# A change to a kernel

A Trainium2 kernel in raw Bass. Each change is traced through the code before it is run; then its result is given, and at the end why.

## The inputs

From the reference program:

~~~python
kernel_name = 'mk_vit_tower_d1_tok_img768_r4_8af5f6'
~~~

The reference program's inputs, by name, type and shape:

~~~text
x: float32 [32, 3, 96, 96]
L0_tok_proj_w: float32 [192, 768]
L0_tok_proj_b: float32 [192]
L0_attn_ww1: float32 [2304, 192]
L0_attn_ww2: float32 [192, 768]
L0_attn_bb2: float32 [192]
L0_attn_sx1: float32 []
L0_attn_zx1: float32 []
L0_attn_sw1: float32 []
L0_attn_zw1: float32 []
L0_attn_sq: float32 []
L0_attn_zq: float32 []
L0_attn_sk: float32 []
L0_attn_zk: float32 []
L0_attn_sa: float32 []
L0_attn_za: float32 []
L0_attn_sv: float32 []
L0_attn_zv: float32 []
L0_attn_sx2: float32 []
L0_attn_zx2: float32 []
L0_attn_sw2: float32 []
L0_attn_zw2: float32 []
L0_ffn_Wg: float32 [192, 4]
L0_ffn_bg: float32 [4]
L0_ffn_W1: float32 [4, 192, 768]
L0_ffn_b1: float32 [4, 768]
L0_ffn_W2: float32 [4, 768, 192]
L0_ffn_b2: float32 [4, 192]
~~~

## The kernel

This version passes the check below. Parts that the changes do not touch are left out, as marked.

~~~python
from contextlib import ExitStack
import concourse.bass as bass
from concourse import mybir
F32 = mybir.dt.float32
BF16 = mybir.dt.bfloat16
F16 = mybir.dt.float16
I16 = mybir.dt.int16
I32 = mybir.dt.int32
U32 = mybir.dt.uint32
ALU = mybir.AluOpType
ACT = mybir.ActivationFunctionType
AX = mybir.AxisListType
P = 128
ROUND = 1.5 * 2.0 ** 23
QMAX = 15.0
EPS = 1e-5
WSCALE = 64.0
YB = 4
NCONST = 3 + 4 + 3 + 4 + 12
X1, W1Q, QQ, KQ, AQ, VQ, X2, W2Q = range(8)
def vit_kernel(nc, patches_d, proj_w_d, proj_b_d, quant_d, ww1_d, ww2_d, bb2_d,
               gate_w_d, gate_b_d, w1_d, b1_d, w2_d, b2_d, out_d):
    _, TT, KE, _ = patches_d.shape
    T = TT * P
    E = proj_w_d.shape[2]
    EC = E // 2
    TAIL = E - P
    NTOK = 36
    IMGS = T // NTOK
    PAIRS = IMGS // 2
    HEADS, DH = 12, 64
    INNER = HEADS * DH
    HB = INNER // P
    _, NEXP, HM = b1_d.shape
    HID = HM * P
    CH = 288
    CI = CH // NTOK
    CHUNKS = T // CH
    PPC = PAIRS // CHUNKS
    HT = HEADS * NTOK
    TRI = 3
    TR = TRI * NTOK
    TRIS = HEADS // TRI
    G3 = HEADS // (2 * TRI)
    SG = 2 * TRIS
    SLOT_TILES = (T + NEXP * (P - 1)) // P
    SLOTS = SLOT_TILES * P
    PICKED = 2
    ROW = 2 * E + 4
    QG, VG = HB // 2, PPC
    with ExitStack() as ctx:
        def sb(name, shape, dt=F32):
            return ctx.enter_context(nc.sbuf_tensor(name, shape, dt))
        def sem(name):
            return ctx.enter_context(nc.semaphore(name))
        def psum(name, shape):
            return ctx.enter_context(nc.psum_tensor(name, shape, F32))
# ... lines 58 to 66 left out
        up_bank = [lin_bank[i // 2][:, i % 2] for i in range(4)]
        slotT_bank = [score_bank[:], probT_bank[:]]
        down_bank = [head_bank[:, 0], head_bank[:, 1]]
        patches = sb("patches", [P, TT, KE, P])
# ... lines 71 to 80 left out
        zr = sb("zr", [P, 8])
        lo = sb("lo", [P, 8])
        hi = sb("hi", [P, 8])
        fac = sb("fac", [P, 8])
        sxw, rq, rk, rv, cexp, ro, so, tmp = (fac[:, i:i + 1] for i in range(8))
        ident = sb("ident", [P, P])
        identb = sb("identb", [P, P], BF16)
        identh = sb("identh", [P, P], F16)
        before = sb("before", [P, P], BF16)
        ones = sb("ones", [P, P], BF16)
        row = sb("row", [P, TT, ROW])
        row16 = row[:].rearrange("p t n -> p (t n)").bitcast(F16).rearrange("p (t n) -> p t n", t=TT)
        blank = sb("blank", [P, ROW])
        stats = sb("stats", [P, 2, 6])
# ... lines 95 to 103 left out
        QROW = G3 * CI * 4 * TR
# ... lines 105 to 109 left out
        VB = 2 * PPC - 1
# ... lines 111 to 115 left out
        dif = sb("dif", [P, 2, SG * NTOK])
        ex = sb("ex", [P, 2, SG * NTOK])
        aint = sb("aint", [P, 2, SG * NTOK], I16)
        aq = sb("aq", [P, 2, SG * NTOK], BF16)
        aT = sb("aT", [P, 2, HT], BF16)
        oint = sb("oint", [P, 2, HB, 4 * NTOK], I16)
        oT = sb("oT", [P, HB, T], BF16)
        xn = sb("xn", [P, 2, E])
        xnT = sb("xnT", [EC, 2, 2, P])
        gate_w = sb("gate_w", [EC, 2, NEXP])
        gate_b = sb("gate_b", [P, NEXP])
        prio = sb("prio", [P, NEXP])
        earlier = sb("earlier", [P, NEXP, NEXP])
        tile_no = sb("tile_no", [P, SLOT_TILES])
        logit = sb("logit", [P, TT, NEXP])
        isbest = sb("isbest", [P, TT, NEXP])
        best = sb("best", [P, TT])
        onehot = sb("onehot", [P, TT + 1, NEXP], BF16)
        ntile = sb("ntile", [P, NEXP])
        first = sb("first", [P, NEXP])
        prod = sb("prod", [P, NEXP, NEXP])
        place = sb("place", [P, TT, NEXP])
        slot = sb("slot", [P, TT], I32)
        started = sb("started", [P, SLOT_TILES, NEXP])
        expert = sb("expert", [P, SLOT_TILES], I32)
        expert_f = sb("expert_f", [P, SLOT_TILES])
        slot_f = sb("slot_f", [P, TT])
        b1 = sb("b1", [P, NEXP, HM])
        b2 = sb("b2", [P, NEXP, E])
        w1 = sb("w1", [P, NEXP, 2, 2, HID], F16)
        w2 = early[:].bitcast(F16).rearrange("p (e m s n) -> p e m s n", e=NEXP, s=2, m=HM)
        warm = sb("warm", [1, 1])
        flat = patches[:].rearrange("p t k n -> p (t k n)")
        w1f = flat[:, 0:NEXP * 2 * HID].rearrange("p (e c n) -> p e c n", e=NEXP, c=2)
        w2f = flat[:, 0:NEXP * 2 * HID].rearrange("p (e n) -> p e n", e=NEXP)[:, :, 0:HM * E].rearrange(
            "p e (m n) -> p e m n", m=HM)
        nx = SLOT_TILES * ROW
        xs = flat[:, 0:nx].rearrange("p (j n) -> p j n", n=ROW)
        xs16 = flat[:, 0:nx].bitcast(F16).rearrange("p (j n) -> p j n", n=2 * ROW)
        late = q[:].rearrange("p b n -> p (b n)").bitcast(F32)
        gs = late[:, 0:2 * HID].bitcast(F16).rearrange("p (b s m n) -> p b s m n", b=2, s=2, m=HM)
        x0 = 2 * HID
        xT = late[:, x0:x0 + 3 * 3 * P // 2].bitcast(F16).rearrange("p (b s n) -> p b s n", b=3, s=3)
        y0 = x0 + 3 * 3 * P // 2
        yo = late[:, y0:y0 + YB * E].rearrange("p (b n) -> p b n", b=YB)
        hres = late[:, y0 + YB * E:y0 + (YB + 2) * E].rearrange("p (b n) -> p b n", b=2)
        g0 = y0 + (YB + 2) * E
        g = late[:, g0:g0 + 2 * HID].rearrange("p (b m n) -> p b m n", b=2, m=HM)
        p0 = g0 + 2 * HID
        picked = late[:, p0:p0 + PICKED * TT * P // 2].bitcast(F16).rearrange("p (j t n) -> p j t n", j=PICKED, t=TT)
        slot_int, slot_no = dif[:, 0, 0:PICKED * P].bitcast(I32), dif[:, 1, 0:PICKED * P]
        slots_d = nc.dram_tensor("slots", (SLOTS, ROW), F32).ap()
        (quant_in, proj_in, bias_in, bb2_in, ww1_in, ww2_in, gate_in, w1_in, b12_in, blank_out,
         scattered) = map(sem, (
             "quant_in", "proj_in", "bias_in", "bb2_in", "ww1_in", "ww2_in", "gate_in", "w1_in", "b12_in",
             "blank_out", "scattered"))
        stored = [sem(f"stored{b}") for b in range(YB)]
        w2_in = [sem(f"w2_in{e}") for e in range(NEXP)]
        patch_in = [sem(f"patch_in{t}") for t in range(TT)]
        xs_in = [sem(f"xs_in{j}") for j in range(SLOT_TILES)]
        pool_step, ident_ok, pad_ok, qpad_ok, blank_ok, const_ok, setup, scales_ok, psum_clear = map(sem, (
            "pool_step", "ident_ok", "pad_ok", "qpad_ok", "blank_ok", "const_ok", "setup", "scales_ok", "psum_clear"))
        w_int, w_quant, emb_ps, h_ok, stat_ok, aggr_ok, var_ok, rstd_ok, rscale_ok, norm_ok, xq_ok = map(sem, (
            "w_int", "w_quant", "emb_ps", "h_ok", "stat_ok", "aggr_ok", "var_ok", "rstd_ok", "rscale_ok",
            "norm_ok", "xq_ok"))
        hb_ok, xqT_ps, xqT_ok = map(sem, ("hb_ok", "xqT_ps", "xqT_ok"))
        lin_ps, lin_int, q_ok, k_ok, v_ok = map(sem, ("lin_ps", "lin_int", "q_ok", "k_ok", "v_ok"))
        s_ps, mx_ok, dif_ok, ex_ok, den_ok, dens_ok, rden_ok, aint_ok, aq_ok = map(sem, (
            "s_ps", "mx_ok", "dif_ok", "ex_ok", "den_ok", "dens_ok", "rden_ok", "aint_ok", "aq_ok"))
        aT_ps, aT_ok, o_ps, o_int, o_ok = map(sem, ("aT_ps", "aT_ok", "o_ps", "o_int", "o_ok"))
        pr_ps, h2_ok, xn_ok, xhi_ok, xlo_ok, xnT_ps, xnT_ok, gate_ps = map(sem, (
            "pr_ps", "h2_ok", "xn_ok", "xhi_ok", "xlo_ok", "xnT_ps", "xnT_ok", "gate_ps"))
        wscaled, whi_ok, wlo_ok, route, onehot_ok, count_ps, slot_ok, expert_ok, picked_ok, slot_no_ok = map(sem, (
            "wscaled", "whi_ok", "wlo_ok", "route", "onehot_ok", "count_ps", "slot_ok", "expert_ok", "picked_ok", "slot_no_ok"))
        slotT_ps, slotT_ok, up_ps, g_ok, ghi_ok, glo_ok, down_ps, res_ok, y_ok = map(sem, (
            "slotT_ps", "slotT_ok", "up_ps", "g_ok", "ghi_ok", "glo_ok", "down_ps", "res_ok", "y_ok"))
        STEPS = PAIRS + 7
        def lin_groups(i):
            if i == -1:
                return [("q", 0, n) for n in range(QG)] + [("k", 0, n) for n in range(QG)]
            out = []
            c, r = divmod(i, PPC)
            if i < 2:
                out += [("v", 0, n) for n in range(i * VG // 2, (i + 1) * VG // 2)]
            if c + 1 < CHUNKS:
                if r == 0:
                    out += [("q", c + 1, n) for n in range(QG)]
                if r == 1:
                    out += [("k", c + 1, n) for n in range(QG)]
                if r >= 2:
                    out += [("v", c + 1, n) for n in range((r - 2) * VG // 2, (r - 1) * VG // 2)]
            return out
        def tiles_at(i, delay):
            return [t for t in range(TT) if i - delay == 4 + min(2 * t, PAIRS - 2)]
        lin_no, lin_order = {}, []
        for i in range(-1, STEPS):
            for x in lin_groups(i):
                lin_no[x] = len(lin_order)
                lin_order.append(x)
        SPLITS = [(1, e, c) for e in range(NEXP) for c in range(2)] + [(2, e, c) for e in range(NEXP) for c in range(2)]
        EARLY = 2 * NEXP
        def split_views(n):
            which, e, c = SPLITS[n]
            if which == 1:
                return w1f[:, e, c], w1[:, e, 0, c], w1[:, e, 1, c]
            ms = slice(c * HM // 2, (c + 1) * HM // 2)
            return w2f[:, e, ms], w2[:, e, ms, 0], w2[:, e, ms, 1]
        def lists_after(j):
            if j < PICKED - 1:
                return []
            return range(PICKED if j == PICKED - 1 else j + 2, min(j + 3, SLOT_TILES))
        WCH = [(s, c) for s in range(3) for c in range(2)] + [(3, c) for c in range(2)]
        def weight_views(n):
            s, c = WCH[n]
            if s < 3:
                cols = slice(s * INNER, (s + 1) * INNER)
                return W1Q, ww1[:, c, cols], wint[0:EC, n % 2], ww1q[:, c, cols]
            ms = slice(c * HB // 2, (c + 1) * HB // 2)
            return W2Q, ww2[:, ms], wint[:, n % 2, 0:HB // 2 * E].rearrange("p (m n) -> p m n", n=E), ww2q[:, ms]
        def load_experts(engine):
            return nc.values_load_multi_w_load_instructions(expert[0:1, :], engines=[engine], min_val=0, max_val=NEXP - 1,
                                                            skip_runtime_bounds_check_because=(
                                                                "between one and all experts have started at a tile"))[1]
        def groups(x):
            return x.rearrange("p (h n) -> p h n", n=NTOK)
        block = ctx.enter_context(nc.Block())
        @block.sync
        def _(sp):
            sp.dma_start(quant[:], quant_d.partition_broadcast(P)).then_inc(quant_in, 16)
            sp.dma_start(proj_w[:], proj_w_d).then_inc(proj_in, 16)
            for t in range(TT):
                sp.dma_start(patches[:, t], patches_d[:, t]).then_inc(patch_in[t], 16)
                if t == 0:
                    sp.dma_start(proj_b[:], proj_b_d.partition_broadcast(P)).then_inc(bias_in, 16)
# ... lines 250 to 255 left out
            sp.wait_ge(emb_ps, TT)
            sp.dma_start(w1f[:, :, 0], w1_d[0:P]).then_inc(w1_in, 16)
            for half in range(2):
                sp.dma_start(w1f[half * TAIL:(half + 1) * TAIL, :, 1], w1_d[P:E]).then_inc(w1_in, 16)
            sp.dma_start(b1[:], b1_d).then_inc(b12_in, 16)
            sp.dma_start(b2[:], b2_d.rearrange("e n -> (e n)").partition_broadcast(P)).then_inc(b12_in, 16)
# ... lines 262 to 264 left out
            for e in range(NEXP):
                sp.wait_ge(wlo_ok, 2 * e + 2)
                sp.dma_start(w2f[:, e], w2_d[:, e]).then_inc(w2_in[e], 16)
            sp.wait_ge(wlo_ok, len(SPLITS))
            sp.wait_ge(scattered, 16 * TT)
            for j in [PICKED] + [j for j in range(SLOT_TILES) if j != PICKED]:
                sp.dma_start(xs[:, j], slots_d[j * P:(j + 1) * P, :]).then_inc(xs_in[j], 16)
        @block.gpsimd
        def _(pool):
            gp = nc.gpsimd
            steps = [0]
            def step(ins):
                steps[0] += 1
                ins.then_inc(pool_step, 1)
                pool.wait_ge(pool_step, steps[0])
            step(gp.memset(ident[:], 0.0))
            step(gp.affine_select(out=ident[:], in_=ident[:], compare_op=ALU.not_equal, fill=1.0, base=0,
                                  pattern=[[-1, P]], channel_multiplier=1))
            gp.tensor_copy(identb[:], ident[:]).then_inc(ident_ok, 1)
            gp.tensor_copy(identh[:], ident[:]).then_inc(ident_ok, 1)
            gp.memset(nhalf[:], -0.5).then_inc(ident_ok, 1)
            gp.memset(xqT[:], 0.0).then_inc(pad_ok, 1)
            gp.memset(q[:].rearrange("p b n -> p (b n)").bitcast(U32), 0).then_inc(qpad_ok, 1)
            pool.wait_ge(ident_ok, 3)
            for t in range(TT):
                pool.wait_ge(var_ok, t + 1)
                gp.tensor_tensor(rstd[:, t:t + 1], veps[:, t:t + 1], nhalf[:], ALU.pow).then_inc(rstd_ok, 1)
            pool.wait_ge(bb2_in, 16)
            for t in range(TT):
                pool.wait_ge(norm_ok, t + 1)
                gp.tensor_tensor(row[:, t, 0:E], row[:, t, 0:E], bb2[:], ALU.add).then_inc(hb_ok, 1)
            step(gp.memset(blank[:, 0:2 * E], 0.0))
            gp.iota(blank[:, 2 * E:ROW].bitcast(I32), pattern=[[0, 4]], base=T, channel_multiplier=1).then_inc(blank_ok, 1)
            gp.iota(row[:, :, 2 * E:ROW].bitcast(I32), pattern=[[P, TT], [0, 4]], base=0,
                    channel_multiplier=1).then_inc(blank_ok, 1)
            step(gp.memset(before[:], 1.0))
            gp.affine_select(out=before[:], in_=before[:], compare_op=ALU.is_gt, fill=0.0, base=0,
                             pattern=[[1, P]], channel_multiplier=-1).then_inc(const_ok, 1)
            gp.memset(ones[:], 1.0).then_inc(const_ok, 1)
            gp.memset(onehot[:, TT], 0.0).then_inc(const_ok, 1)
            for e in range(NEXP):
                gp.memset(prio[:, e:e + 1], float(NEXP - e)).then_inc(const_ok, 1)
                if e:
                    gp.memset(earlier[:, e, 0:e], 1.0).then_inc(const_ok, 1)
                gp.memset(earlier[:, e, e:], 0.0).then_inc(const_ok, 1)
            for j in range(SLOT_TILES):
                gp.memset(tile_no[:, j:j + 1], float(j)).then_inc(const_ok, 1)
            def split(n):
                w, whi, wlo = split_views(n)
                gp.tensor_scalar(w, w, WSCALE, None, ALU.mult).then_inc(wscaled, 1)
                pool.wait_ge(wscaled, n + 1)
                gp.tensor_copy(whi, w).then_inc(whi_ok, 1)
                pool.wait_ge(whi_ok, n + 1)
                gp.tensor_tensor(wlo, w, whi, ALU.subtract).then_inc(wlo_ok, 1)
            pool.wait_ge(w1_in, 48)
            split(0)
            split(1)
            for t in range(TT):
                if t + 2 < EARLY:
                    split(t + 2)
                pool.wait_ge(var_ok, TT + t + 1)
                gp.tensor_tensor(rstd[:, t:t + 1], veps[:, t:t + 1], nhalf[:], ALU.pow).then_inc(rstd_ok, 1)
            pool.wait_ge(ex_ok, PAIRS)
            step(gp.iota(slot_int, pattern=[[1, PICKED * P]], base=0, channel_multiplier=0))
            gp.tensor_copy(slot_no, slot_int).then_inc(slot_no_ok, 1)
            pool.wait_ge(blank_out, 16 * SLOT_TILES)
            pool.wait_ge(xlo_ok, TT)
            pool.wait_ge(xhi_ok, TT)
            pool.wait_ge(slot_ok, 1)
            for t in range(TT):
                gp.indirect_dma_start(out=slots_d, out_offset=bass.IndirectOffsetOnAxis(ap=slot[:, t:t + 1], axis=0),
                                      in_=row[:, t, :], in_offset=None,
                                      bounds_check=SLOTS - 1, oob_is_err=False).then_inc(scattered, 16)
            for j in range(SLOT_TILES):
                pool.wait_ge(y_ok, j + 1)
                gp.indirect_dma_start(out=out_d, out_offset=bass.IndirectOffsetOnAxis(
                                          ap=xs[:, j, 2 * E:2 * E + 1].bitcast(I32), axis=0),
                                      in_=yo[:, j % YB, :], in_offset=None,
                                      bounds_check=T - 1, oob_is_err=False).then_inc(stored[j % YB], 16)
            for b in range(YB):
                pool.wait_ge(stored[b], 16 * (SLOT_TILES // YB))
        @block.scalar
        def _(act):
            a = nc.scalar
            def weights(n):
                s, w, wi, _ = weight_views(n)
                if n >= 2:
                    act.wait_ge(w_quant, n - 1)
                a.activation(wi, w, ACT.Copy, scale=inv[0:w.shape[0], s:s + 1]).then_inc(w_int, 1)
            def tokens_T(c):
                act.wait_ge(xqT_ps, c + 1)
                off = c * CH % P
                a.copy(xqT[:, :, c * CI:(c + 1) * CI, 0:NTOK],
                       xqT_bank[:, :, off:off + CH].rearrange("p c (i n) -> p c i n", n=NTOK)).then_inc(xqT_ok, 1)
            def linear(x):
                kind, c, n = x
                j = lin_no[x]
                bank = lin_bank[j % 2]
                act.wait_ge(lin_ps, j + 1)
                if kind == "v":
# ... lines 365 to 367 left out
                    if p >= 2:
                        act.wait_ge(v_ok, p - 1)
                    a.activation(vint[:, p % 2].rearrange("p (s n) -> p s n", s=2), bank[:, :, 0:INNER // 2],
                                 ACT.Copy, scale=rv).then_inc(lin_int, 1)
                    return
                m = 2 * n
                if kind == "k":
                    m += HB
                if c >= 1 and n == 0:
                    act.wait_ge(q_ok if kind == "q" else k_ok, 4 * c if kind == "q" else c)
                a.activation(qkint[:, m:m + 2], bank[:, :, 0:CH], ACT.Copy,
                             scale=rq if kind == "q" else rk).then_inc(lin_int, 1)
            def split_high(n):
                act.wait_ge(w2_in[SPLITS[n][1]], 16)
                w, whi, _ = split_views(n)
                a.activation(whi, w, ACT.Copy, scale=WSCALE).then_inc(whi_ok, 1)
            act.wait_ge(scales_ok, 1)
            act.wait_ge(ww1_in, 16)
# ... lines 386 to 399 left out
            for i in range(STEPS):
# ... lines 401 to 411 left out
                if 0 <= p < PAIRS:
# ... lines 413 to 416 left out
                    for hp in range(2):
                        rows = slice(DH * hp, DH * hp + DH)
                        a.activation(dst[rows].rearrange("p m (r n) -> p r m n", r=2),
                                     head_bank[rows, :, 0:HT].rearrange("p r (m h n) -> p r m h n", m=HB, h=2)[:, :, :, hp],
                                     ACT.Copy, scale=ro[rows]).then_inc(o_int, 1)
                for x in lin_groups(i)[1:]:
                    linear(x)
# ... lines 424 to 439 left out
            a.activation(warm[:], nhalf[0:1], ACT.Gelu)
            for n in range(EARLY, len(SPLITS)):
                split_high(n)
            act.wait_ge(b12_in, 32)
            act.wait_ge(expert_ok, 1)
            experts = load_experts(mybir.EngineType.Activation)
            for j, e in enumerate(experts):
                for m in range(HM):
                    n = j * HM + m
# ... lines 449 to 451 left out
                    a.activation(g[:, j % 2, m], up_bank[n % 4][:, 0:P], ACT.Gelu, scale=1.0 / WSCALE,
                                 bias=b1[:, bass.ds(e, 1), m]).then_inc(g_ok, 1)
        @block.vector
        def _(dve):
            d = nc.vector
            steps = [0]
            def step(ins):
                steps[0] += 1
                ins.then_inc(setup, 1)
                dve.wait_ge(setup, steps[0])
            def mul(out, x, y):
                step(d.tensor_tensor(out, x, y, ALU.mult))
# ... lines 464 to 466 left out
            step(d.reciprocal(inv[:], scl))
            step(d.tensor_scalar(zr[:], zero, ROUND, ROUND, ALU.add, ALU.subtract))
            step(d.tensor_scalar(lo[:], zr[:], -1.0, None, ALU.mult))
            step(d.tensor_scalar(hi[:], zr[:], -1.0, QMAX, ALU.mult, ALU.add))
            mul(sxw, scl[:, X1:X1 + 1], scl[:, W1Q:W1Q + 1])
            mul(rq, sxw, inv[:, QQ:QQ + 1])
# ... lines 473 to 480 left out
            def clip(out, x, s, n=P, base=0):
                return d.tensor_scalar(out, x, lo[base:base + n, s:s + 1], hi[base:base + n, s:s + 1],
                                       ALU.max, ALU.min)
            def weights(n):
                s, w, wi, wq = weight_views(n)
                dve.wait_ge(w_int, n + 1)
                clip(wq, wi, s, w.shape[0]).then_inc(w_quant, 1)
            def moments(t, n):
                d.bn_stats(stats[:, n % 2], row[:, t, 0:E]).then_inc(stat_ok, 1)
            def variance(t, n):
                dve.wait_ge(stat_ok, n + 1)
                d.bn_aggr(mv[:, t], stats[:, n % 2]).then_inc(aggr_ok, 1)
            def guard(t, n):
                dve.wait_ge(aggr_ok, n + 1)
                d.tensor_scalar(veps[:, t:t + 1], mv[:, t, 1:2], EPS, None, ALU.add).then_inc(var_ok, 1)
            def token_scale(t):
                dve.wait_ge(rstd_ok, t + 1)
                d.tensor_tensor(rscale[:, t:t + 1], rstd[:, t:t + 1], inv[:, X1:X1 + 1], ALU.mult).then_inc(rscale_ok, 1)
            def round_tokens(t):
                dve.wait_ge(rscale_ok, t + 1)
                d.tensor_scalar(xint[:, t % 2], row[:, t, 0:E], mv[:, t, 0:1], rscale[:, t:t + 1],
                                ALU.subtract, ALU.mult).then_inc(norm_ok, 1)
            def clip_tokens(t):
                dve.wait_ge(norm_ok, t + 1)
                clip(xq[:, t], xint[:, t % 2], X1).then_inc(xq_ok, 1)
            def linear(x):
                kind, c, n = x
                dve.wait_ge(lin_int, lin_no[x] + 1)
                if kind == "q":
# ... lines 510 to 513 left out
                    for g in range(G3):
                        for upper in range(2):
                            rows = slice(DH * upper, DH * upper + DH)
                            clip(q_slots[rows, c % 2, g, :, upper:upper + 11:5], qkint[rows, TRI * g:TRI * (g + 1)].rearrange(
                                     "p t (i n) -> p i t n", n=NTOK), QQ, DH, DH * upper).then_inc(q_ok, 1)
                elif kind == "k":
                    if c >= 2:
                        dve.wait_ge(s_ps, (c - 1) * PPC)
                    clip(k[:, c % 2], qkint[:, HB:2 * HB], KQ).then_inc(k_ok, 1)
                else:
                    p = c * PPC + n
                    if p >= VB:
                        dve.wait_ge(o_ps, p - VB + 1)
                    clip(v[:, p % VB], vint[:, p % 2], VQ).then_inc(v_ok, 1)
            def clips_of(i):
                return [x for x in lin_groups(i) if x[0] == "v" or x[2] == QG - 1]
            def split_low(n):
                w, whi, wlo = split_views(n)
                dve.wait_ge(whi_ok, n + 1)
                d.scalar_tensor_tensor(wlo, w, WSCALE, whi, ALU.mult, ALU.subtract).then_inc(wlo_ok, 1)
            for t in range(TT):
                dve.wait_ge(emb_ps, t + 1)
# ... lines 536 to 559 left out
            for i in range(STEPS):
# ... lines 561 to 571 left out
                if new:
# ... lines 573 to 575 left out
                    d.tensor_tensor(groups(dif[0:TR, b]), groups(score_bank[0:TR, 0:SG * NTOK]),
                                    mx[0:TR, b].unsqueeze(2).to_broadcast([TR, SG, NTOK]),
                                    ALU.subtract).then_inc(dif_ok, 1)
                for t in tiles_at(i, 1):
                    dve.wait_ge(hb_ok, t + 1)
# ... lines 581 to 587 left out
                if old:
                    dve.wait_ge(den_ok, p + 1)
                    d.tensor_scalar(dens[0:TR, ob], den[0:TR, ob], scl[0:TR, AQ:AQ + 1], None,
                                    ALU.mult).then_inc(dens_ok, 1)
                clipped = clips_of(i - 1) if i else []
                values = [x for x in clipped if x[0] == "v"]
                for x in values[:1]:
# ... lines 595 to 613 left out
                for t in tiles_at(i, 3):
                    dve.wait_ge(xhi_ok, t + 1)
                    d.tensor_tensor(row16[:, t, 3 * E:4 * E], xn[:, t % 2], row16[:, t, 2 * E:3 * E],
                                    ALU.subtract).then_inc(xlo_ok, 1)
                for t in tiles_at(i, 1):
                    variance(t, TT + t)
# ... lines 620 to 624 left out
                for t in tiles_at(i, 2):
# ... lines 626 to 629 left out
                    d.tensor_scalar(xn[:, t % 2], row[:, t, 0:E], mv[:, t, 0:1], rstd[:, t:t + 1],
                                    ALU.subtract, ALU.mult).then_inc(xn_ok, 1)
            routed = [0]
            def rstep(ins):
                routed[0] += 1
                ins.then_inc(route, 1)
                dve.wait_ge(route, routed[0])
            def each_expert(x, n=TT):
                return x.unsqueeze(2).to_broadcast([P, n, NEXP])
            def each_tile(x, n=TT):
                return x.unsqueeze(1).to_broadcast([P, n, NEXP])
            dve.wait_ge(gate_in, 32)
            dve.wait_ge(const_ok, NCONST)
# ... lines 643 to 648 left out
            rstep(d.tensor_reduce(best[:], logit[:], AX.X, ALU.max))
            d.tensor_tensor(onehot[:, 0:TT], logit[:], each_expert(best[:]), ALU.is_equal).then_inc(onehot_ok, 1)
            dve.wait_ge(onehot_ok, 1)
            dve.wait_ge(count_ps, 1)
            counts = lin_bank[0][:, 0, 0:(TT + 1) * NEXP].rearrange("p (t e) -> p t e", e=NEXP)
            rstep(d.tensor_scalar(ntile[:], counts[:, TT], 1.0 / P, (P - 1) / 2 / P, ALU.mult, ALU.add))
            rstep(d.tensor_scalar(ntile[:], ntile[:], ROUND, ROUND, ALU.add, ALU.subtract))
            rstep(d.tensor_tensor(prod[:], earlier[:], each_tile(ntile[:], NEXP), ALU.mult))
            rstep(d.tensor_reduce(first[:], prod[:], AX.X, ALU.add))
            rstep(d.scalar_tensor_tensor(place[:], each_tile(first[:]), float(P), counts[:, 0:TT], ALU.mult, ALU.add))
            rstep(d.tensor_tensor(place[:], place[:], onehot[:, 0:TT], ALU.mult))
            rstep(d.tensor_reduce(slot_f[:], place[:], AX.X, ALU.add))
            d.tensor_copy(slot[:], slot_f[:]).then_inc(slot_ok, 1)
            rstep(d.tensor_tensor(started[:], each_expert(tile_no[:], SLOT_TILES), each_tile(first[:], SLOT_TILES),
                                  ALU.is_ge))
            rstep(d.tensor_reduce(expert_f[:], started[:], AX.X, ALU.add))
            d.tensor_scalar(expert[:], expert_f[:], -1.0, None, ALU.add).then_inc(expert_ok, 1)
            def pick(j):
                for t in range(TT):
                    d.tensor_scalar(picked[:, j, t], slot_no[:, j * P:(j + 1) * P], slot_f[:, t:t + 1], None,
                                    ALU.is_equal).then_inc(picked_ok, 1)
            dve.wait_ge(slot_no_ok, 1)
            for j in range(PICKED):
                pick(j)
            def slots_T(j):
                dve.wait_ge(slotT_ps, j + 1)
                if j >= 3:
                    dve.wait_ge(up_ps, (j - 2) * HM)
                bank = slotT_bank[j % 2]
                bank = bank[:, 0:3 * P] if j < PICKED else bank[:, 0:3 * P // 2].bitcast(F16)
                d.tensor_copy(xT[:, j % 3], bank.rearrange("p (s n) -> p s n", s=3)).then_inc(slotT_ok, 1)
            rest = len(SPLITS) - EARLY
            for j in range(PICKED):
                for n in range(j * rest // PICKED, (j + 1) * rest // PICKED):
                    split_low(EARLY + n)
                slots_T(j)
            def finish(j):
                e = experts[j]
                if j < PICKED:
                    dve.wait_ge(xs_in[j], 16)
                d.tensor_tensor(hres[:, j % 2], xs[:, j, 0:E], b2[:, bass.ds(e, 1), :].rearrange("p e n -> p (e n)"),
                                ALU.add).then_inc(res_ok, 1)
                dve.wait_ge(res_ok, 2 * j + 1)
                dve.wait_ge(down_ps, j + 1)
                d.scalar_tensor_tensor(hres[:, j % 2], down_bank[j % 2][:, E:2 * E], 1.0 / WSCALE, hres[:, j % 2],
                                       ALU.mult, ALU.add).then_inc(res_ok, 1)
                dve.wait_ge(res_ok, 2 * j + 2)
                if j >= YB:
                    dve.wait_ge(stored[j % YB], 16 * (j // YB))
                d.scalar_tensor_tensor(yo[:, j % YB], down_bank[j % 2][:, 0:E], 1.0 / WSCALE, hres[:, j % 2],
                                       ALU.mult, ALU.add).then_inc(y_ok, 1)
            dve.wait_ge(expert_ok, 1)
            experts = load_experts(mybir.EngineType.DVE)
            dve.wait_ge(b12_in, 32)
            for j in range(SLOT_TILES):
                if j == PICKED - 1:
                    slots_T(PICKED)
                for half in range(2):
                    ms = slice(half * HM // 2, (half + 1) * HM // 2)
                    dve.wait_ge(g_ok, j * HM + ms.stop)
                    if j >= 2 and half == 0:
# ... lines 710 to 712 left out
                    d.tensor_tensor(gs[:, j % 2, 1, ms], g[:, j % 2, ms], gs[:, j % 2, 0, ms],
                                    ALU.subtract).then_inc(glo_ok, 1)
                for n in lists_after(j):
                    if n > PICKED:
                        slots_T(n)
                if j >= 1:
# ... lines 719 to 721 left out
        def _(pe):
            mm = nc.tensor.matmul
            def embed(t):
                pe.wait_ge(patch_in[t], 16)
                if t >= 3:
                    pe.wait_ge(h_ok, t - 2)
                for kc in range(KE):
                    last = mm(emb_bank[t % 3][:, 0:E], patches[:, t, kc], proj_w[:, kc], start=kc == 0, stop=kc == KE - 1)
                last.then_inc(emb_ps, 1)
            def tokens_T(c):
                pe.wait_ge(xq_ok, c * CH // P + 3)
                if c >= 1:
                    pe.wait_ge(xqT_ok, c)
                for x in range(3):
                    t = c * CH // P + x
                    for h in range(2):
                        last = nc.tensor.transpose(xqT_bank[:, h, x * P:(x + 1) * P], xq[:, t, h * EC:(h + 1) * EC], identb[:])
                last.then_inc(xqT_ps, 1)
            def linear(x):
                kind, c, n = x
                j = lin_no[x]
                bank = lin_bank[j % 2]
                if j >= 2:
                    pe.wait_ge(lin_int, j - 1)
# ... lines 746 to 748 left out
                for half in range(2):
                    for kc in range(2):
                        if kind == "v":
                            p, w0 = c * PPC + n, 2 * INNER + half * INNER // 2
                            last = mm(bank[:, half, 0:INNER // 2], xqT[:, kc, 2 * p:2 * p + 2, :].rearrange("p i n -> p (i n)"),
                                      ww1q[:, kc, w0:w0 + INNER // 2], start=kc == 0, stop=kc == 1)
                        else:
                            m = 2 * n + half + (HB if kind == "k" else 0)
                            last = mm(bank[:, half, 0:CH], ww1q[:, kc, m * P:(m + 1) * P],
                                      xqT[:, kc, c * CI:(c + 1) * CI, 0:NTOK], start=kc == 0, stop=kc == 1)
                last.then_inc(lin_ps, 1)
            def scores(p):
# ... lines 761 to 764 left out
                for par in range(2):
                    i = 2 * r + par
                    cols = slice(i * NTOK, (i + 1) * NTOK)
                    for g in range(G3):
                        for tri in range(2):
                            s0 = ((par * G3 + g) * 2 + tri) * NTOK
                            for x in range(2):
                                part = 2 * tri + x
                                q0 = (g * CI + i) * 4 * TR + part * TR
                                last = mm(score_bank[:, s0:s0 + NTOK], q[:, c % 2, q0:q0 + P],
                                          k[:, c % 2, TRI * g + tri + x, cols], start=x == 0, stop=x == 1)
# ... lines 776 to 790 left out
            def attend(p):
# ... lines 792 to 795 left out
                for m in range(HB):
                    for hp in range(2):
                        for par in range(2):
                            rows = slice(64 * par, 64 * par + NTOK)
                            h = 2 * m + hp
                            last = mm(head_bank[:, par, h * NTOK:(h + 1) * NTOK],
                                      v[rows, p % VB, m * P:(m + 1) * P],
                                      aT[rows, p % 2, h * NTOK:(h + 1) * NTOK], start=True, stop=True)
                last.then_inc(o_ps, 1)
            def project(t):
                if 1 <= t < TT - 1:
                    pe.wait_ge(h2_ok, t)
                if t == TT - 1:
                    pe.wait_ge(lin_int, len(lin_order))
                pe.wait_ge(dif_ok, min(5 + 2 * t, PAIRS))
                pe.wait_ge(o_ok, -(-(t + 1) * P // (4 * NTOK)))
                pe.wait_ge(w_quant, len(WCH))
                for m in range(HB):
                    last = mm(proj_bank[t], oT[:, m, t * P:(t + 1) * P], ww2q[:, m], start=m == 0,
                              stop=m == HB - 1)
                last.then_inc(pr_ps, 1)
            def norm_T(t):
                if 1 <= t < TT - 1:
                    pe.wait_ge(xnT_ok, t)
                pe.wait_ge(xn_ok, t + 1)
                for c in range(2):
                    last = nc.tensor.transpose(xnT_bank[t][0:EC, c * P:(c + 1) * P],
                                               xn[:, t % 2, c * EC:(c + 1) * EC], ident[:])
                last.then_inc(xnT_ps, 1)
            def gate(t):
                pe.wait_ge(xnT_ok, t + 1)
                pe.wait_ge(gate_in, 32)
                for c in range(2):
                    last = mm(gate_bank[:, t * NEXP:(t + 1) * NEXP], xnT[:, t % 2, c], gate_w[:, c],
                              start=c == 0, stop=c == 1)
                last.then_inc(gate_ps, 1)
# ... lines 832 to 854 left out
                    linear(x)
                if 2 <= i < CHUNKS:
                    pe.wait_ge(aT_ok, i - 1)
                    tokens_T(i)
                for t in tiles_at(i, 0):
                    project(t)
                if 0 <= i - 2 < PAIRS:
                    attend(i - 2)
                for x in lin_groups(i)[1:]:
                    linear(x)
                for t in tiles_at(i, 3):
                    pe.wait_ge(aT_ok, min(i - 1, PAIRS))
                    norm_T(t)
                if 0 <= i - 1 < PAIRS:
                    probs_T(i - 1)
                for t in tiles_at(i, 4):
                    pe.wait_ge(o_int, 2 * min(i - 1, PAIRS))
                    gate(t)
            pe.wait_ge(onehot_ok, 1)
            pe.wait_ge(const_ok, NCONST)
            pe.wait_ge(xnT_ok, TT)
            count = lin_bank[0][:, 0, 0:(TT + 1) * NEXP]
            mm(count, before[:], onehot[:].rearrange("p t e -> p (t e)"), start=True, stop=False)
            for t in range(TT):
                last = mm(count[:, (t + 1) * NEXP:].rearrange("p (t e) -> p t e", e=NEXP), ones[:],
                          onehot[:, t:t + 1].to_broadcast([P, TT - t, NEXP]), start=False, stop=t == TT - 1)
            last.then_inc(count_ps, 1)
            def pieces(x, j):
                hi, lo = x[:, j, 2 * E:3 * E], x[:, j, 3 * E:4 * E]
                return [(hi[:, 0:P], 0, P, 0), (lo[:, 0:P], 0, P, 1), (hi[:, P:E], 0, TAIL, 2), (lo[:, P:E], TAIL, P, 2)]
            def slots_T(j):
                pe.wait_ge(xs_in[j], 16)
                if j >= 2:
                    pe.wait_ge(slotT_ok, j - 1)
                out = slotT_bank[j % 2][:, 0:3 * P // 2].bitcast(F16).rearrange("p (s n) -> p s n", s=3)
                for x, r0, r1, s in pieces(xs16, j):
                    last = nc.tensor.transpose(out[r0:r1, s], x, identh[:])
                last.then_inc(slotT_ps, 1)
            def pick(j):
                pe.wait_ge(picked_ok, (j + 1) * TT)
                for n in range(4):
                    for t in range(TT):
                        x, r0, r1, s = pieces(row16, t)[n]
                        last = mm(slotT_bank[j % 2][r0:r1, s * P:(s + 1) * P], x,
                                  picked[:, j, t], start=t == 0, stop=t == TT - 1)
                last.then_inc(slotT_ps, 1)
            PASSES = [(0, 0, 0, P), (0, 0, 1, P), (1, 0, 0, P), (0, 1, 2, P), (1, 1, 2, TAIL)]
            def up(j, m):
                n = j * HM + m
                if n >= 4:
                    pe.wait_ge(g_ok, n - 3)
                for x, (part, c, piece, rows) in enumerate(PASSES):
                    we = w1[0:rows, bass.ds(experts[j], 1), part, c, m * P:(m + 1) * P].rearrange("p e n -> p (e n)")
                    last = mm(up_bank[n % 4][:, 0:P], we, xT[0:rows, j % 3, piece],
                              start=x == 0, stop=x == len(PASSES) - 1)
                last.then_inc(up_ps, 1)
            def down(j, m):
                if m % (HM // 2) == 0:
                    pe.wait_ge(glo_ok, 2 * j + m // (HM // 2) + 1)
                if j >= 2 and m == 0:
                    pe.wait_ge(y_ok, j - 1)
                we = w2[:, bass.ds(experts[j], 1), m].rearrange("p e s n -> p (e s n)")
                mm(down_bank[j % 2][:, 0:2 * E], gs[:, j % 2, 0, m], we, start=m == 0, stop=False)
                last = mm(down_bank[j % 2][:, 0:E], gs[:, j % 2, 1, m], we[:, 0:E], start=False, stop=m == HM - 1)
                if m == HM - 1:
                    last.then_inc(down_ps, 1)
            pe.wait_ge(expert_ok, 1)
            experts = load_experts(mybir.EngineType.PE)
            pe.wait_ge(xhi_ok, TT)
            pe.wait_ge(xlo_ok, TT)
            pe.wait_ge(h2_ok, TT)
            for j in range(PICKED):
                pick(j)
            pe.wait_ge(wlo_ok, EARLY)
            for j in range(SLOT_TILES):
                pe.wait_ge(slotT_ok, j + 1)
                if j == 1:
                    pe.wait_ge(wlo_ok, len(SPLITS))
                for m in range(HM):
                    up(j, m)
                    if j >= 1 and m >= 1:
                        down(j - 1, m - 1)
                if j >= 1:
                    down(j - 1, HM - 1)
                for n in lists_after(j):
                    slots_T(n)
            for m in range(HM):
                down(SLOT_TILES - 1, m)
_OUT = ((32, 36, 192), "float32")
def kernel(**inputs):
    import numpy as np
    import concourse.bacc as bacc
    from concourse.bass_utils import run_bass_kernel_spmd
    a = {k: np.asarray(x) for k, x in inputs.items()}
    imgs, cin, hh, ww = a["x"].shape
    ps = 16
    kdim = cin * ps * ps
    tok = imgs * (hh // ps) * (ww // ps)
    emb = a["L0_tok_proj_w"].shape[0]
    inner = a["L0_attn_ww2"].shape[1]
    nexp, _, hid = a["L0_ffn_W1"].shape
    x = a["x"].reshape(imgs, cin, hh // ps, ps, ww // ps, ps).transpose(1, 3, 5, 0, 2, 4)
    x = x.reshape(kdim // 128, 128, tok // 128, 128).transpose(1, 2, 0, 3)
    names = ("x1", "w1", "q", "k", "a", "v", "x2", "w2")
    quant = np.concatenate([a[f"L0_attn_s{n}"].reshape(1) for n in names] +
                           [a[f"L0_attn_z{n}"].reshape(1) for n in names])
    def rows(w, r):
        return w.reshape(w.shape[0] // r, r, w.shape[1]).transpose(1, 0, 2)
    arrays = {
        "patches": x,
        "proj_w": rows(a["L0_tok_proj_w"].T, 128),
        "proj_b": a["L0_tok_proj_b"],
        "quant": quant,
        "ww1": rows(a["L0_attn_ww1"].T, emb // 2),
        "ww2": rows(a["L0_attn_ww2"].T, 128),
        "bb2": a["L0_attn_bb2"],
        "gate_w": rows(a["L0_ffn_Wg"], emb // 2),
        "gate_b": a["L0_ffn_bg"],
        "w1": a["L0_ffn_W1"].transpose(1, 0, 2),
        "b1": a["L0_ffn_b1"].reshape(nexp, hid // 128, 128).transpose(2, 0, 1),
        "w2": a["L0_ffn_W2"].reshape(nexp, hid // 128, 128, emb).transpose(2, 0, 1, 3),
# ... lines 976 to 979 left out
    for name, arr in arrays.items():
        sent[f"in_{name}"] = np.ascontiguousarray(arr)
        args.append(nc.dram_tensor(f"in_{name}", arr.shape, mybir.dt.from_np(arr.dtype), kind="ExternalInput").ap())
    args.append(nc.dram_tensor("out_0", (tok, emb), F32, kind="ExternalOutput").ap())
    vit_kernel(nc, *args)
    r = run_bass_kernel_spmd(nc, [sent], core_ids=[0])
    return r.results[0]["out_0"].reshape(_OUT[0])
~~~

## The check

Each version is built for the chip and then run in the instruction-level simulator with its race detector on. The run must end, and the outputs must be finite and agree with the reference within bounds. A version can fail by a data race, a semaphore race, a deadlock, NaN or inf, wrong values, a read of memory that it has not written, or a refusal by the build. The simulator fills memory that was never written with NaN and refuses most reads of bytes that still belong to an earlier tile.

## Change 1, to the kernel above

~~~diff
--- before.py
+++ after.py
@@ -142,7 +142,7 @@
         slot_f = sb("slot_f", [P, TT])
         b1 = sb("b1", [P, NEXP, HM])
         b2 = sb("b2", [P, NEXP, E])
-        w1 = sb("w1", [P, NEXP, 2, 2, HID], F16)
+        w1 = sb("w1", [P, NEXP, 3, HID], F16)
         w2 = early[:].bitcast(F16).rearrange("p (e m s n) -> p e m s n", e=NEXP, s=2, m=HM)
         warm = sb("warm", [1, 1])
         flat = patches[:].rearrange("p t k n -> p (t k n)")
@@ -155,8 +155,8 @@
         late = q[:].rearrange("p b n -> p (b n)").bitcast(F32)
         gs = late[:, 0:2 * HID].bitcast(F16).rearrange("p (b s m n) -> p b s m n", b=2, s=2, m=HM)
         x0 = 2 * HID
-        xT = late[:, x0:x0 + 3 * 3 * P // 2].bitcast(F16).rearrange("p (b s n) -> p b s n", b=3, s=3)
-        y0 = x0 + 3 * 3 * P // 2
+        xT = late[:, x0:x0 + 3 * 2 * P].bitcast(F16).rearrange("p (b s n) -> p b s n", b=3, s=4)
+        y0 = x0 + 3 * 2 * P
         yo = late[:, y0:y0 + YB * E].rearrange("p (b n) -> p b n", b=YB)
         hres = late[:, y0 + YB * E:y0 + (YB + 2) * E].rearrange("p (b n) -> p b n", b=2)
         g0 = y0 + (YB + 2) * E
@@ -217,7 +217,7 @@
         def split_views(n):
             which, e, c = SPLITS[n]
             if which == 1:
-                return w1f[:, e, c], w1[:, e, 0, c], w1[:, e, 1, c]
+                return w1f[:, e, c], w1[:, e, 2 * c], w1[:, e, 1 + c]
             ms = slice(c * HM // 2, (c + 1) * HM // 2)
             return w2f[:, e, ms], w2[:, e, ms, 0], w2[:, e, ms, 1]
         def lists_after(j):
@@ -315,7 +315,9 @@
                 pool.wait_ge(wscaled, n + 1)
                 gp.tensor_copy(whi, w).then_inc(whi_ok, 1)
                 pool.wait_ge(whi_ok, n + 1)
-                gp.tensor_tensor(wlo, w, whi, ALU.subtract).then_inc(wlo_ok, 1)
+                rows = slice(TAIL if SPLITS[n][2] else 0, P)
+                gp.tensor_tensor(wlo[rows], w[rows], whi[rows], ALU.subtract).then_inc(wlo_ok, 1)
+                pool.wait_ge(wlo_ok, n + 1)
             pool.wait_ge(w1_in, 48)
             split(0)
             split(1)
@@ -675,8 +677,9 @@
                 if j >= 3:
                     dve.wait_ge(up_ps, (j - 2) * HM)
                 bank = slotT_bank[j % 2]
-                bank = bank[:, 0:3 * P] if j < PICKED else bank[:, 0:3 * P // 2].bitcast(F16)
-                d.tensor_copy(xT[:, j % 3], bank.rearrange("p (s n) -> p s n", s=3)).then_inc(slotT_ok, 1)
+                bank = bank if j < PICKED else bank[:, 0:2 * P].bitcast(F16)
+                d.tensor_copy(xT[:, j % 3, 0:3], bank[:, 0:3 * P].rearrange("p (s n) -> p s n", s=3)).then_inc(slotT_ok, 1)
+                d.tensor_copy(xT[0:TAIL, j % 3, 3], bank[0:TAIL, 3 * P:4 * P]).then_inc(slotT_ok, 1)
             rest = len(SPLITS) - EARLY
             for j in range(PICKED):
                 for n in range(j * rest // PICKED, (j + 1) * rest // PICKED):
@@ -881,30 +884,31 @@
             last.then_inc(count_ps, 1)
             def pieces(x, j):
                 hi, lo = x[:, j, 2 * E:3 * E], x[:, j, 3 * E:4 * E]
-                return [(hi[:, 0:P], 0, P, 0), (lo[:, 0:P], 0, P, 1), (hi[:, P:E], 0, TAIL, 2), (lo[:, P:E], TAIL, P, 2)]
+                return [(hi[:, 0:P], 0, P, 0), (lo[:, 0:P], 0, P, 1), (hi[:, P:E], 0, TAIL, 2), (hi[:, P:E], TAIL, P, 2),
+                        (lo[:, P:E], 0, TAIL, 3)]
             def slots_T(j):
                 pe.wait_ge(xs_in[j], 16)
                 if j >= 2:
-                    pe.wait_ge(slotT_ok, j - 1)
-                out = slotT_bank[j % 2][:, 0:3 * P // 2].bitcast(F16).rearrange("p (s n) -> p s n", s=3)
+                    pe.wait_ge(slotT_ok, 2 * (j - 1))
+                out = slotT_bank[j % 2][:, 0:2 * P].bitcast(F16).rearrange("p (s n) -> p s n", s=4)
                 for x, r0, r1, s in pieces(xs16, j):
                     last = nc.tensor.transpose(out[r0:r1, s], x, identh[:])
                 last.then_inc(slotT_ps, 1)
             def pick(j):
                 pe.wait_ge(picked_ok, (j + 1) * TT)
-                for n in range(4):
+                for n in range(5):
                     for t in range(TT):
                         x, r0, r1, s = pieces(row16, t)[n]
                         last = mm(slotT_bank[j % 2][r0:r1, s * P:(s + 1) * P], x,
                                   picked[:, j, t], start=t == 0, stop=t == TT - 1)
                 last.then_inc(slotT_ps, 1)
-            PASSES = [(0, 0, 0, P), (0, 0, 1, P), (1, 0, 0, P), (0, 1, 2, P), (1, 1, 2, TAIL)]
+            PASSES = [(0, 0, P), (0, 1, P), (1, 0, P), (2, 2, P), (2, 3, TAIL)]
             def up(j, m):
                 n = j * HM + m
                 if n >= 4:
                     pe.wait_ge(g_ok, n - 3)
-                for x, (part, c, piece, rows) in enumerate(PASSES):
-                    we = w1[0:rows, bass.ds(experts[j], 1), part, c, m * P:(m + 1) * P].rearrange("p e n -> p (e n)")
+                for x, (part, piece, rows) in enumerate(PASSES):
+                    we = w1[0:rows, bass.ds(experts[j], 1), part, m * P:(m + 1) * P].rearrange("p e n -> p (e n)")
                     last = mm(up_bank[n % 4][:, 0:P], we, xT[0:rows, j % 3, piece],
                               start=x == 0, stop=x == len(PASSES) - 1)
                 last.then_inc(up_ps, 1)
@@ -927,7 +931,7 @@
                 pick(j)
             pe.wait_ge(wlo_ok, EARLY)
             for j in range(SLOT_TILES):
-                pe.wait_ge(slotT_ok, j + 1)
+                pe.wait_ge(slotT_ok, 2 * (j + 1))
                 if j == 1:
                     pe.wait_ge(wlo_ok, len(SPLITS))
                 for m in range(HM):
~~~

### Trace

1. Hunks in order.
 - `w1` goes from `[P, NEXP, 2, 2, HID]` to `[P, NEXP, 3, HID]`.
 - `xT` gets four pieces per buffer instead of three, and `y0` moves by the same amount, so `yo`, `hres`, `g` and `picked` move too.
 - `split_views` maps (e, c) to high slot `2 * c` and low slot `1 + c`.
 - The Pool `split` restricts its subtract to `rows` and adds a wait on `wlo_ok`.
 - The Vector `slots_T` makes two copies, each adding 1 to `slotT_ok`.
 - PE `pieces`, `slots_T`, `pick`, `PASSES` and `up` use five pieces, four slots and the new `w1` index.
 - The PE tile loop waits for `2 * (j + 1)`.

2. Sizes. The output shape gives E = 192, so EC = 96 and TAIL = 64; T = 1152 and TT = 9. `NCONST` is 3 + 4 + 3 + 4 + 12, so NEXP = 4 and SLOT_TILES = (1152 + 508) // 128 = 12. `w1` shrinks from four HID rows per expert to three, so SBUF use falls.

3. Does `late` still fit inside `q`? `xT` takes 3·2·128 = 768 words, up from 576. The view is 1536 fp16 = 3·4·128, which matches `b=3, s=4`. The end of `picked` is 2·HID + 768 + 4·192 + 2·192 + 2·HID + 2·9·128/2 = 4·HID + 3072 words. `w1f` takes 8·HID words of `patches`, which is 9·6·128 = 6912 words with KE = 768/128 = 6, so HID ≤ 864; being a multiple of 128, HID ≤ 768. The end is then at most 6144. `q` has two halves, each read as far as (8 + 7)·432 + 324 + 128 = 6932 bf16, so at least about 6900 words. It fits, and the offsets chain through `y0`, so the regions stay disjoint.

4. What does `w1` hold after the Pool splits? For c = 0, high goes to slot 0 and low to slot 1. For c = 1, both views are slot 2. `gp.tensor_copy(whi, w)` writes all 128 rows, and `pool.wait_ge(whi_ok, n + 1)` follows. The subtract then takes rows 64..127, reading `whi[rows]` and writing the same bytes element for element. The SP queue loaded the tail of W1 into both halves of `w1f[:, :, 1]`. Rows 0..63 therefore end as the high part, rows 64..127 as the low part of the same weights. The operands are SBUF tensors starting at partition 64, and the Trainium skill's GPSIMD page gives each core its own 16 partitions, so the subset concerns cores 4 to 7 only.

5. Can the new wait on `wlo_ok` hang, or be met by another engine's increment? Pool waits for n + 1 right after its own increment number n + 1, with n from 0 to 7. Vector increments `wlo_ok` only in `split_low(8)` and later, after the route and after `xn` for all tiles. `xn` for t = 5 needs the second-round rstd for that tile, which Pool issues after `split(7)` and its wait. Within Pool's range, only Pool increments. SP's `wlo_ok` waits at 2, 4, 6, 8 still follow the full scale and high copy of both chunks, so the W2 load cannot land under a read of `w1f`. Hence the wait only adds order.

6. Do the five passes give the same products? (0, 0, P) is Whi·xhi for channels 0..127. (0, 1, P) is Whi·xlo there. (1, 0, P) is Wlo·xhi there. (2, 2, P) pairs rows 0..63 Whi with piece 2 rows 0..63 and rows 64..127 Wlo with piece 2 rows 64..127. The new `pieces` puts `hi[:, P:E]` in both halves of piece 2, so this is Whi·xhi + Wlo·xhi for the tail. (2, 3, TAIL) is Whi·xlo for the tail. These are the six terms of the old version; the sum is unchanged up to order.

7. Is every byte of `xT` that `up` reads written? The first copy fills pieces 0..2 on 128 partitions. The second fills piece 3 on rows 0..63, and `up` reads piece 3 only on `0:rows` = 0..63. The bank side matches: piece 2 gets both halves, and piece 3 rows 0..63 get the fifth entry. No unwritten row is touched.

8. PSUM extent. `pick` now reaches column 511, and the transposes use 256 words viewed as 512 fp16. 512 fp32 is exactly one 2 KiB bank. The declarations of `score_bank` and `probT_bank` stand in the left-out lines 58 to 66, so whether each spans the full 512 columns is not visible; printed uses reach 384.

9. Does the start flag of a later piece spoil an earlier one? The groups run one after another: n = 0 for nine t, then n = 1, up to n = 4. The Trainium skill's PSUM page says a first matmul clears written bits over the bank in the written quadrants, not the data. Finished pieces keep their sums; n = 3 writes quadrants 2 and 3, and n = 4 writes quadrants 0 and 1 in new columns. No group is open when another starts. Transposed outputs are 128 contiguous fp16 starting at multiples of 256 bytes, so every pair is an aligned word.

10. `slotT_ok` counts. Vector adds 2 per tile: 2 after j = 0, 4 after j = 1, 24 after j = 11. PE `slots_T(2)` needs 2, both copies of bank 0's last user; j = 5 needs 8, through tile 3; j = 11 needs 20, through tile 9. The tile loop needs 2 at j = 0, 12 at j = 5 and 24 at j = 11. An odd count cannot satisfy an even wait early, since one engine issues all increments and its queue is strict FIFO. No other printed wait uses `slotT_ok`.

11. Reuse of `xT[:, j % 3]`: `dve.wait_ge(up_ps, (j - 2) * HM)` stands ahead of both copies. At j = 3 it means tile 0's passes have finished; at j = 11 it means tiles through 8. The second copy is therefore covered.

12. Does a new wait close a cycle? At j = 1, PE issues `slots_T(2)` (needs 2) and `slots_T(3)` (needs 4); both counts were reached before `up(1, ...)`. At j = 2, `slots_T(4)` needs 6, already required by that tile's own wait. Progress is the same as with the old counts.

13. Earlier users of bank columns 384..511. `pick` waits on `picked_ok`, `xhi_ok`, `xlo_ok` and `h2_ok` for all tiles, so scores, transposed probabilities and gate results have been consumed. Bank-level order does not depend on the added columns.

14. Weighing. No fault was found. The riskiest new access is the in-place subtract on `w1` slot 2, read by PE as two different parts; `pool.wait_ge(whi_ok, n + 1)` and PE's `pe.wait_ge(wlo_ok, EARLY)` close it. What remains open is the unseen width of the two banks. The forecast is that the version passes.

Verdict before the run: it passes the check (chance of passing: 88 in 100).

### Result

The version passed the check.

## Why change 1 passed

A near version failed with a data race:

~~~text
RaceCondition: Serialization hazard (Pool instruction with Q7 core 0 reading SBUF partitions 64-79 then Pool instruction with Q7 core 4 reading SBUF partitions 64-79): the earlier instruction is Pool instruction #66 and engine Pool is only synchronized with Pool instructions through #65 when the current instruction issues; two Q7 cores both reading, or both writing, the same 16 SBUF partitions at the same time can corrupt data and hang the Pool engine (seen on trn2 hardware). Make the Pool engine wait for the earlier instruction's completion before it issues the current one.
Earlier instruction:
[cut]
~~~

From that version to this one:

~~~diff
--- before.py
+++ after.py
@@ -318,4 +318,5 @@
                 rows = slice(TAIL if SPLITS[n][2] else 0, P)
                 gp.tensor_tensor(wlo[rows], w[rows], whi[rows], ALU.subtract).then_inc(wlo_ok, 1)
+                pool.wait_ge(wlo_ok, n + 1)
             pool.wait_ge(w1_in, 48)
             split(0)
~~~

The place where it could most easily break is the partial subtract on the Pool queue. For c = 1, `rows` is 64 to 127, so `gp.tensor_tensor(wlo[rows], w[rows], whi[rows], ALU.subtract)` starts at partition 64. In a Pool compute instruction the Q7 cores are counted from the operand's start partition, so core 0 takes 64 to 79. The full-height instructions before and after it give those partitions to core 4.

The near version lacked only `pool.wait_ge(wlo_ok, n + 1)`. Its message has core 0, then core 4, reading partitions 64-79, with Pool known complete only through the instruction before. `pool.wait_ge(whi_ok, n + 1)` already orders the high copy ahead of the subtract. The unordered pair is therefore likely a c = 1 subtract and the next full-height Pool instruction; after `split(1)` that is `gp.tensor_scalar` of `split(2)`. The new wait holds Pool until the subtract has completed.

The deciding rule comes from the message. The GPSIMD page adds that consecutive Pool instructions are no barrier between cores. The kernel before the change subtracted on all 128 rows, so every core kept its own partitions and no wait was needed. For c = 0 the rows start at 0 and the map agrees too.

On a chip. No chip run of this version is shown, and a pass in the simulator leaves that open.

The trace in hindsight. The forecast was right, but the decisive risk was not recognised. Step 4 is false in "the subset concerns cores 4 to 7 only": the operand starts at partition 64 and spans 64 rows, so cores 0 to 3 work on it. Step 5 tested the added wait for hanging and foreign increments, never for what it protects. Step 14 named `pool.wait_ge(whi_ok, n + 1)` and `pe.wait_ge(wlo_ok, EARLY)` as the closing lines for slot 2; neither separates the subtract from the next Pool instruction, which `pool.wait_ge(wlo_ok, n + 1)` does. Step 8 rested on left-out bank declarations; the pass settles that both banks hold 512 columns in the simulator. The counts in steps 2, 3, 10 and 12 recompute correctly.

To carry over. When a Pool instruction is narrowed to rows that start above partition 0, recount which Q7 core serves each 16 partitions, and check for a completion wait against the Pool instructions on both sides that touch the same partitions from another start.
